# A change to a kernel

A Trainium2 kernel in raw Bass. Each change is traced through the code before it is run; then its result is given, and at the end why.

## The inputs

From the reference program:

~~~python
kernel_name = 'mk_macaron_d1_jaxref_r8_06abbe'
_drawn_inputs = setup_inputs
def setup_inputs(seed: int=0):
    np.random.seed(seed)
    _w = jnp.asarray
    def _L0_attn_setup():
        import jax, jax.numpy as jnp
        import numpy as np
        EMBED = 128
        HEADS = 16
        key = jax.random.key(seed)
        ks = jax.random.split(key, 6)
        N, S = (1, 512)
        half = EMBED // 2
        x = jax.random.normal(ks[0], (N, S, EMBED), dtype=jnp.float32)
        Wq = jax.random.normal(ks[1], (half, half), dtype=jnp.float32) * 0.02
        Wk = jax.random.normal(ks[2], (half, half), dtype=jnp.float32) * 0.02
        Wv = jax.random.normal(ks[3], (half, half), dtype=jnp.float32) * 0.02
        Wo = jax.random.normal(ks[4], (EMBED, half), dtype=jnp.float32) * 0.02
        bo = jnp.zeros((EMBED,), dtype=jnp.float32)
        return {'x': x, 'Wq': Wq, 'Wk': Wk, 'Wv': Wv, 'Wo': Wo, 'bo': bo}
    _L0_attn_in = _L0_attn_setup()
    def _L0_ffn_setup():
        import jax, jax.numpy as jnp
        import numpy as np
        E, TOP_K, D, H = (8, 2, 128, 256)
        B, S = (2, 256)
        key = jax.random.key(seed)
        ks = jax.random.split(key, 10)
        s = 0.02
        return {'x': jax.random.normal(ks[0], (B, S, D), dtype=jnp.float32), 'gate_w': jax.random.normal(ks[1], (E, D), dtype=jnp.float32) * s, 'gate_b': jnp.zeros((E,), dtype=jnp.float32), 'w0': jax.random.normal(ks[2], (E, H, D), dtype=jnp.float32) * s, 'b0': jnp.zeros((E, H), dtype=jnp.float32), 'w1': jax.random.normal(ks[3], (E, H, D), dtype=jnp.float32) * s, 'b1': jnp.zeros((E, H), dtype=jnp.float32), 'w2': jax.random.normal(ks[4], (E, D, H), dtype=jnp.float32) * s, 'b2': jnp.zeros((E, D), dtype=jnp.float32)}
    _L0_ffn_in = _L0_ffn_setup()
    _d = {'L0_attn_x': _L0_attn_in['x'], 'L0_attn_Wq': _L0_attn_in['Wq'], 'L0_attn_Wk': _L0_attn_in['Wk'], 'L0_attn_Wv': _L0_attn_in['Wv'], 'L0_attn_Wo': _L0_attn_in['Wo'], 'L0_attn_bo': _L0_attn_in['bo'], 'L0_ffn_gate_w': _L0_ffn_in['gate_w'], 'L0_ffn_gate_b': _L0_ffn_in['gate_b'], 'L0_ffn_w0': _L0_ffn_in['w0'], 'L0_ffn_b0': _L0_ffn_in['b0'], 'L0_ffn_w1': _L0_ffn_in['w1'], 'L0_ffn_b1': _L0_ffn_in['b1'], 'L0_ffn_w2': _L0_ffn_in['w2'], 'L0_ffn_b2': _L0_ffn_in['b2']}
    _x0 = _d['L0_attn_x']
    _d['L0_attn_x'] = jax.random.normal(jax.random.fold_in(jax.random.key(seed), 1), (16, 256, 128), dtype=_x0.dtype)
    del _x0
    return _d
def setup_inputs(seed=0):
    import zlib
    import numpy as np
    out = dict(_drawn_inputs(seed))
    spreads = {'L0_attn_bo': (0.0, 0.1),
     'L0_ffn_gate_b': (0.0, 0.1),
     'L0_ffn_b0': (0.0, 0.8),
     'L0_ffn_b1': (0.0, 0.8),
     'L0_ffn_b2': (0.0, 0.1)}
    factors = {'L0_attn_Wq': 8.0,
     'L0_attn_Wk': 8.0,
     'L0_attn_Wv': 8.0,
     'L0_attn_Wo': 8.0,
     'L0_ffn_w0': 8.0,
     'L0_ffn_w1': 8.0,
     'L0_ffn_w2': 7.903}
    for name, (base, spread) in spreads.items():
        noise = np.random.default_rng([zlib.crc32(name.encode()), seed]).standard_normal(out[name].shape)
        drawn = base * np.exp(spread * noise) if base else spread * noise
        out[name] = jnp.asarray(drawn.astype(out[name].dtype))
    for name, factor in factors.items():
        out[name] = (out[name] * factor).astype(out[name].dtype)
    return out
~~~

## The kernel

This version passes the check below. Parts that the changes do not touch are left out, as marked.

~~~python
from contextlib import ExitStack
import concourse.bass as bass
from concourse import mybir
ALU = mybir.AluOpType
ACT = mybir.ActivationFunctionType
AX = mybir.AxisListType
F32 = mybir.dt.float32
F32R = mybir.dt.float32r
BF16 = mybir.dt.bfloat16
U32 = mybir.dt.uint32
I32 = mybir.dt.int32
P = 128
NB, S = 16, 256
TOKENS = NB * S
TILES = TOKENS // P
E, HID = 8, 256
CH = HID // P
UNITS = E * CH
T = 512
TG = T // P
GROUPS = TOKENS // T
NH, DH, HALF = 16, 4, 64
EPS = 1e-5
SLOTS = 256
REGION = TOKENS + SLOTS
LISTED = (2 * TOKENS + E * (SLOTS - 1)) // SLOTS
SPARE = LISTED - 2 * TOKENS // SLOTS
ROWS = E * REGION + SPARE * SLOTS
LIMITS = TOKENS // SLOTS
W1H, W1L, W0H, W0L, W2H, W2L = (i * HID for i in range(6))
WCOLS = 6 * HID
B1, B0, B2, BCOLS = 0, CH, 2 * CH, 2 * CH + 1
def wait(eng, sem, value):
    if value > 0:
        eng.wait_ge(sem, value)
def macaron(nc, x, gate_wT, gate_b, w0T, b0T, w1T, b1T, w2T, b2, wqT, wkT, wvT, woT, bo, out):
    x_dram = x.rearrange("b (p j) d -> p b j d", j=2)
    out_dram = out.rearrange("b (p j) d -> p b j d", j=2)
    kq_dram = nc.dram_tensor("kq_pieces", [NB, 4, 2, HALF, S], BF16)
    x_rows = nc.dram_tensor("x_rows", [ROWS, P], F32)
    y_rows = nc.dram_tensor("y_rows", [LISTED * SLOTS, P], F32)
    with ExitStack() as ctx:
        def sb(name, shape, dt=F32):
            return ctx.enter_context(nc.sbuf_tensor(name, shape, dt))
        xs = sb("x_tokens", [P, TILES, P])
        ident = sb("ident", [P, P])
        identb = sb("identb", [P, P], BF16)
        before = sb("before", [P, P], BF16)
        ones = sb("ones", [P, P], BF16)
        w_table = sb("w_table", [P, E, WCOLS], F32R)
        b_table = sb("b_table", [P, E, BCOLS])
        wqk_hi, wqk_lo = sb("wqk_hi", [P, P], F32R), sb("wqk_lo", [P, P], F32R)
        wv_hi, wv_lo = sb("wv_hi", [P, HALF], F32R), sb("wv_lo", [P, HALF], F32R)
        wo_hi, wo_lo = sb("wo_hi", [P, P], F32R), sb("wo_lo", [P, P], F32R)
        gw_hl, gw_h0 = sb("gate_w_hi_lo", [P, 2 * E], F32R), sb("gate_w_hi_0", [P, 2 * E], F32R)
        gb = sb("gate_b_sb", [P, E])
        bo_sb = sb("bo_sb", [P, P])
        numbers_i = sb("numbers_i", [P, 98], I32)
        numbers = sb("numbers", [P, 98])
        neg_half = sb("neg_half", [P, TG])
        eps_sb = sb("eps_sb", [P, TG])
        zeros = sb("zeros", [P, 2 * P])
        ps = ctx.enter_context(nc.psum_tensor("ps", [P, 8, T], F32))
        const = dict(ident=ident, before=before, ones=ones, gw_hl=gw_hl, gw_h0=gw_h0, gb=gb, neg_half=neg_half,
                     eps=eps_sb, zeros=zeros, iota=numbers[:, 0:E], limit=numbers[:, 8:8 + LIMITS],
                     base=numbers[:, 24:24 + E], upto=numbers[:, 32:96], block=numbers[:, 96:97],
                     first_row=numbers[:, 97:98])
        route = router(nc, ctx, xs, const, ps, x_rows)
        blocks = experts(nc, ctx, route, const, w_table, b_table, ps, x_rows, y_rows)
        attn = attention(nc, ctx, xs, ident, identb, wqk_hi, wqk_lo, wv_hi, wv_lo, wo_hi, wo_lo, bo_sb,
                         eps_sb, neg_half, kq_dram, ps, route, blocks, y_rows)
        first_ffn(nc, ctx, xs, x_dram, const, numbers_i, numbers, identb, w_table, b_table,
                  dict(w0=w0T, w1=w1T, w2=w2T, b2=b2, wq=wqT, wk=wkT, wv=wvT, wo=woT, bo=bo, gate_w=gate_wT,
                       gate_b=gate_b, b0=b0T, b1=b1T),
                  (wqk_hi, wqk_lo, wv_hi, wv_lo, wo_hi, wo_lo, bo_sb), x_rows, route, blocks)
        attn["run"]()
        second_ffn(nc, ctx, xs, out_dram, y_rows, route, blocks)
def router(nc, c, xs, const, ps, x_rows):
    BANKS = ((6, 7), (2,))
    RX = 3
    def sb(n, shape, dt=F32):
        return c.enter_context(nc.sbuf_tensor(f"route_{n}", shape, dt))
    def sem(n):
        return c.enter_context(nc.semaphore(f"route_{n}"))
    stats, mv = sb("stats", [P, TG, 6]), sb("mv", [P, 2, TG, 2])
    vare, rstd = sb("vare", [P, TG]), sb("rstd", [P, 2, TG])
    xn = sb("xn", [P, RX, TG, P])
    x_hi, x_lo = sb("x_hi", [P, T], F32R), sb("x_lo", [P, T], F32R)
    pre, logits, top = sb("pre", [P, TG, E]), sb("logits", [P, TG, E]), sb("top", [P, TG, E])
# ... lines 90 to 97 left out
    over, blocks = sb("over", [P, E, LIMITS]), sb("blocks", [P, E])
    summed, ends = sb("summed", [P, E, E]), sb("ends", [P, E])
# ... lines 100 to 102 left out
    gaps, moved = sb("gaps", [P, GROUPS * 2 * TG, E]), sb("moved", [P, GROUPS * 2 * TG])
    y_at = sb("y_at", [P, 2, GROUPS, 2, TG], U32)
    listed, tail_row = sb("listed", [P, 2, 2], I32), sb("tail_row", [P, 2, E], I32)
    bn_done, stats_ready, rstd_step, xn_ready = sem("bn_done"), sem("stats_ready"), sem("rstd_step"), sem("xn_ready")
    xT_ready, xhi_done, xsplit_ready = sem("xT_ready"), sem("xhi_done"), sem("xsplit_ready")
    logits_ready, pre_done, logits_done = sem("logits_ready"), sem("pre_done"), sem("logits_done")
    top_done, diff_ready, index_done, topf_done = sem("top_done"), sem("diff_ready"), sem("index_done"), sem("topf_done")
# ... lines 110 to 118 left out
    def tile(g, t):
        return g % GROUPS * TG + t
    def begin(dve, turn):
        wait(dve, pos_ready, GROUPS * turn)
        nc.vector.memset(run[:, 0, :], 0.0).then_inc(run_ready, 1)
    def dve_stats(dve, g):
        wait(dve, rstd_step, 2 * (g - 1))
        for t in range(TG):
            i = nc.vector.bn_stats(stats[:, t, :], xs[:, tile(g, t), :])
        i.then_inc(bn_done, 1)
        dve.wait_ge(bn_done, g + 1)
        nc.vector.memset(spare[:, 0:1], 0.0)
        for t in range(TG):
            i = nc.vector.bn_aggr(mv[:, g % 2, t, :], stats[:, t, :])
        i.then_inc(stats_ready, 1)
    def pool_rstd(pool, g):
        pool.wait_ge(stats_ready, g + 1)
        wait(pool, xn_ready, g - 1)
        nc.gpsimd.tensor_tensor(vare[:], mv[:, g % 2, :, 1], const["eps"][:], ALU.add).then_inc(rstd_step, 1)
        pool.wait_ge(rstd_step, 2 * g + 1)
        nc.gpsimd.tensor_tensor(rstd[:, g % 2], vare[:], const["neg_half"][:], ALU.pow).then_inc(rstd_step, 1)
    def dve_norm(dve, g):
        dve.wait_ge(rstd_step, 2 * g + 2)
        wait(dve, xT_ready, g - RX + 1)
        wait(dve, sent[g % RX], 16 * 2 * TG * (g // RX))
        for t in range(TG):
            i = nc.vector.tensor_scalar(xn[:, g % RX, t, :], xs[:, tile(g, t), :], mv[:, g % 2, t, 0:1],
                                        rstd[:, g % 2, t:t + 1], ALU.subtract, ALU.mult)
        i.then_inc(xn_ready, 1)
    def pe_transpose(pe, g):
        pe.wait_ge(xn_ready, g + 1)
# ... lines 150 to 170 left out
        nc.vector.tensor_tensor(pre[:], two[:, :, 1], const["gb"][:].unsqueeze(1).broadcast_to([P, TG, E]),
                                ALU.add).then_inc(pre_done, 1)
# ... lines 173 to 199 left out
        nc.vector.tensor_tensor(pick[:, g % GROUPS], const["iota"].unsqueeze(1).unsqueeze(1).broadcast_to([P, 2, TG, E]), choice,
                                ALU.is_equal).then_inc(match_done, 1)
# ... lines 202 to 221 left out
    def dve_positions(dve, g):
# ... lines 223 to 225 left out
        dve.wait_ge(prod_done, g + 1)
        nc.vector.tensor_reduce(place[:], prod[:], AX.X, ALU.add).then_inc(place_done, 1)
        dve.wait_ge(place_done, g + 1)
        nc.vector.scalar_tensor_tensor(out=rows[:, :, g * TG:(g + 1) * TG], in0=top_f[:].rearrange("p t r -> p r t"),
                                       scalar=float(REGION), in1=place[:], op0=ALU.mult, op1=ALU.add).then_inc(rows_ready, 1)
    def pool_send(pool, g):
        pool.wait_ge(rows_ready, g + 1)
        for t in range(TG):
            for r in range(2):
                to = bass.IndirectOffsetOnAxis(ap=rows[:, r, g * TG + t:g * TG + t + 1], axis=0)
                nc.gpsimd.indirect_dma_start(out=x_rows[:, :], out_offset=to, in_=xn[:, g % RX, t, :],
                                             in_offset=None).then_inc(sent[g % RX], 16)
    def all_sent(eng, turn):
        for i in range(RX):
# ... lines 240 to 244 left out
        nc.vector.tensor_tensor(tail_row[:, turn], total, const["base"], ALU.add).then_inc(list_ready, 1)
# ... lines 246 to 265 left out
        nc.vector.scalar_tensor_tensor(out=closed[:], in0=ends[:], scalar=-float(SLOTS), in1=const["base"],
                                       op0=ALU.mult, op1=ALU.add).then_inc(list_step, 1)
# ... lines 268 to 270 left out
    def dve_find(dve, turn):
# ... lines 272 to 278 left out
        nc.vector.tensor_tensor(y_at[:, turn], own, moved[:].rearrange("p (g r t) -> p g r t", r=2, t=TG),
                                ALU.subtract).then_inc(found, 1)
    def y_offset(turn, tile, r):
        g, t = divmod(tile, TG)
        return bass.IndirectOffsetOnAxis(ap=y_at[:, turn, g, r, t:t + 1], axis=0)
    return dict(begin=begin, dve_stats=dve_stats, pool_rstd=pool_rstd, dve_norm=dve_norm, pe_transpose=pe_transpose,
                act_hi=act_hi, dve_lo=dve_lo, pe_logits=pe_logits, dve_top=dve_top, act_tanh=act_tanh,
                dve_weights=dve_weights, dve_pick=dve_pick, pe_positions=pe_positions, dve_positions=dve_positions,
                pool_send=pool_send, dve_list=dve_list, dve_find=dve_find, found=found, y_offset=y_offset, all_sent=all_sent, list_ready=list_ready, listed=listed,
                tail_row=tail_row, w12=w12)
def experts(nc, c, route, const, w_table, b_table, ps, x_rows, y_rows):
    XR, WR, AR, YR = 4, 4, 3, 3
    H1, H0, XT, Y, YT = (0, 1), (2, 3), 4, 5, 6
    AHEAD, Y_LAG, ROW_LAG = 2, 2, 3
    def sem(n):
        return c.enter_context(nc.semaphore(f"experts_{n}"))
# ... lines 295 to 301 left out
    def allocate(late, turn):
        def sb(n, shape, dt=F32):
            m[n] = late.enter_context(nc.sbuf_tensor(f"experts{turn}_{n}", shape, dt))
# ... lines 305 to 404 left out
    def dve_xlo(dve, j):
        dve.wait_ge(xhi_done, j + 1)
        nc.vector.tensor_tensor(m["x_lo"][:, j % 2, :], ps[:, XT, 0:SLOTS], m["x_hi"][:, j % 2, :].bitcast(F32),
                                ALU.subtract).then_inc(xlo_done, 1)
# ... lines 409 to 438 left out
    def sp(sp, turn):
# ... lines 440 to 447 left out
        for j in js:
# ... lines 449 to 454 left out
            if n in own:
                sp.wait_ge(rows_done, n + 1)
                i = n - own.start
                sp.dma_start(y_rows[i * SLOTS:(i + 1) * SLOTS, :].rearrange("(p i) d -> p i d", i=2), m["y_tokens"][:, n % YR]).then_inc(y_out[n % YR], 16)
    def all_out(eng, turn):
        for i in range(YR):
            eng.wait_ge(y_out[i], 16 * len(range(i, LISTED * (turn + 1), YR)))
    return dict(allocate=allocate, pe=pe, act=act, dve=dve, pool=pool, sp=sp, all_out=all_out)
def attention(nc, c, xs, ident, identb, wqk_hi, wqk_lo, wv_hi, wv_lo, wo_hi, wo_lo, bo_sb, eps_sb,
              neg_half, kq_dram, ps, route, blocks, y_rows):
    NJ = 4
    HG = NH // NJ
    KP, KM = 24, 27
    SCALE = float(P // NH) ** -0.5
    UR = NH
    SBK, O, MISC_A, MISC_B = (3, 4), 5, 6, 7
    SA = (0, 1) * 8
    def sb(n, shape, dt=F32):
        return c.enter_context(nc.sbuf_tensor(f"attn_{n}", shape, dt))
    def sem(n):
        return c.enter_context(nc.semaphore(f"attn_{n}"))
    YG = 4
    qa, ka, va = [], [], []
    ones_rows = sb("ones_rows", [3, S], BF16)
    stats, mv = sb("stats", [P, 2, 6]), sb("mv", [P, 2, 2])
    vare, rstd = sb("vare", [P, 2]), sb("rstd", [P, 2])
    xn = sb("xn", [P, 2, 2, HALF])
    xT = sb("xT", [P, S], F32R)
    kqp = sb("kqp", [P, 3, S], BF16)
    rem = sb("rem", [P, S])
    spare = sb("spare", [P, 1])
    yg = yw = y_sum = pt = nm = nmr = mp = mT = oT = rsum = otok = osp = oTs = None
    mp_zero, zeros_out, slot0_zeroed = sem("mp_zero"), sem("zeros_out"), sem("slot0_zeroed")
    zeroed, ones_made, ones_in, v_init = sem("zeroed"), sem("ones_made"), sem("ones_in"), sem("v_init")
    bn_done, stats_ready, rstd_step, xn_ready = sem("bn_done"), sem("stats_ready"), sem("rstd_step"), sem("xn_ready")
    xT_ready, xhi_done, xT_split = sem("xT_ready"), sem("xhi_done"), sem("xT_split")
    proj_ready, p0_done, v_copied = sem("proj_ready"), sem("p0_done"), sem("v_copied")
    rem_done, p1_done, pieces_ready = sem("rem_done"), sem("p1_done"), sem("pieces_ready")
# ... lines 493 to 500 left out
    gathered, scaled = [sem(f"gathered{i}") for i in range(YG)], sem("scaled")
    summed, combined = sem("summed"), sem("combined")
    def first(v, n=1):
        return v < n
    def valid(b):
        return 0 <= b < NB
    def run_steps(eng, step):
        for s in range(NB + 3):
            step(eng, s, s % 4)
    AT = dict(project=3, xT=8, mT=2, otok1=6, oTs=10, out=12, otok0=11, values3=1, values0=5)
    BATCH = dict(project=1, xT=2, mT=-1, otok1=-3, oTs=-3, out=-3, otok0=-2)
# ... lines 512 to 522 left out
        before = misc_uses(s - 1, bank)
# ... lines 524 to 528 left out
    ROUTE = 5
    def turn(s, k):
        g, odd = divmod(s - ROUTE, 2)
        return (g, odd * UR + k) if 0 <= g < GROUPS - 1 else (g, None)
# ... lines 533 to 592 left out
    MISC_OTOK = (MISC_A, MISC_B)
# ... lines 594 to 707 left out
                route["act_hi"](act, GROUPS + g)
            if u == 15:
                route["act_tanh"](act, GROUPS + g)
    def pool_rstd(pool, b):
        wait(pool, stats_ready, b + 1)
        nc.gpsimd.tensor_tensor(vare[:], mv[:, :, 1], eps_sb[:, 0:2], ALU.add).then_inc(rstd_step, 1)
        pool.wait_ge(rstd_step, 2 * b + 1)
        nc.gpsimd.tensor_tensor(rstd[:], vare[:], neg_half[:, 0:2], ALU.pow).then_inc(rstd_step, 1)
    def tiles(b):
        return xs[:, 2 * b:2 * b + 2, :]
    def pool_gather(pool, b):
        if b == 0:
            blocks["all_out"](pool, 0)
            pool.wait_ge(route["found"], 1)
        wait(pool, scaled, b - YG + 1)
        for t in range(2):
            for r in range(2):
                nc.gpsimd.indirect_dma_start(out=yg[:, b % YG, t, r, :], out_offset=None, in_=y_rows[:, :],
                                             in_offset=route["y_offset"](0, 2 * b + t, r)).then_inc(gathered[b % YG], 16)
    def pool_combine(pool, b):
        pool.wait_ge(gathered[b % YG], 16 * 4 * (b // YG + 1))
        wait(pool, summed, b)
        w = route["w12"][:, :, 2 * b:2 * b + 2].rearrange("p r t -> p t r").unsqueeze(3).broadcast_to([P, 2, 2, P])
        nc.gpsimd.tensor_tensor(yw[:], yg[:, b % YG], w, ALU.mult).then_inc(scaled, 1)
        pool.wait_ge(scaled, b + 1)
        wait(pool, combined, b)
        nc.gpsimd.tensor_tensor(y_sum[:], yw[:, :, 0], yw[:, :, 1], ALU.add).then_inc(summed, 1)
        pool.wait_ge(summed, b + 1)
        nc.gpsimd.tensor_tensor(tiles(b), tiles(b), y_sum[:], ALU.add).then_inc(combined, 1)
    def pool_bias(pool, b):
        wait(pool, xn_ready, b + 1)
        nc.gpsimd.tensor_tensor(tiles(b), tiles(b), bo_sb[:].unsqueeze(1).broadcast_to([P, 2, P]),
                                ALU.add).then_inc(bias_added, 1)
    def pool_olow(pool, b):
        wait(pool, ohi_done, b + 1)
        if not first(b):
            wait(pool, oTs_ready, b)
        nc.gpsimd.tensor_tensor(osp[:, :, 1, :], otok[:], osp[:, :, 0, :], ALU.subtract).then_inc(osp_ready, 1)
    def pool_piece2(pool, b):
        wait(pool, p1_done, b + 1)
        nc.gpsimd.tensor_tensor(kqp[:, 2, :], rem[:], kqp[:, 1, :], ALU.subtract).then_inc(pieces_ready, 1)
    def pool_values_init(pool, i):
        pool.memset(va[i][:], 0.0).then_inc(v_init, 1)
        pool.wait_ge(v_init, 2 * i + 1)
        pool.memset(va[i][:, :, :, DH:DH + 1], 1.0).then_inc(v_init, 1)
    def pool_slot_init(pool, i):
        pool.memset(qa[i].bitcast(U32), 0).then_inc(zeroed, 1)
        pool.memset(ka[i].bitcast(U32), 0).then_inc(zeroed, 1)
        pool_values_init(pool, i)
    def pool_step(pool, s, sl):
        if valid(s + 2):
            pool_rstd(pool, s + 2)
        g, u = turn(s, 0)
        if u == 0:
            route["pool_rstd"](pool, GROUPS + g)
        if valid(s + 1):
            pool_piece2(pool, s + 1)
        if first(s, 2):
            pool_slot_init(pool, s + 2)
        if valid(s + 2):
            pool_bias(pool, s + 2)
        if valid(s - 3):
            pool_olow(pool, s - 3)
        if valid(s + 3):
            pool_combine(pool, s + 3)
        if valid(s + 4):
            pool_gather(pool, s + 4)
        if u == UR:
            route["pool_send"](pool, GROUPS + g)
    def dve_route_stats(dve, g):
        dve.wait_ge(x_updated, 2 * g + 2)
        if g == 0:
            route["begin"](dve, 1)
        route["dve_stats"](dve, GROUPS + g)
    def dve_stats(dve, b):
        dve.wait_ge(combined, b + 1)
        if not first(b):
            wait(dve, xn_ready, b)
        for j in range(2):
            i = nc.vector.bn_stats(stats[:, j, :], xs[:, 2 * b + j, :])
        i.then_inc(bn_done, 1)
        wait(dve, bn_done, b + 1)
        nc.vector.memset(spare[:], 0.0)
        for j in range(2):
            i = nc.vector.bn_aggr(mv[:, j, :], stats[:, j, :])
        i.then_inc(stats_ready, 1)
    def dve_norm(dve, b):
        wait(dve, rstd_step, 2 * b + 2)
        if not first(b):
            wait(dve, xT_ready, b)
        for j in range(2):
            i = nc.vector.tensor_scalar(xn[:, j], xs[:, 2 * b + j, 0:HALF].unsqueeze(1).broadcast_to([P, 2, HALF]),
                                        mv[:, j, 0:1], rstd[:, j:j + 1], ALU.subtract, ALU.mult)
        i.then_inc(xn_ready, 1)
    def dve_xlo(dve, b):
        wait(dve, xhi_done, b + 1)
        nc.vector.tensor_tensor(xT[HALF:P, :], ps[HALF:P, MISC_A, 0:S], xT[HALF:P, :].bitcast(F32),
                                ALU.subtract).then_inc(xT_split, 1)
# ... lines 806 to 924 left out
    def sp_step(sp, s, sl):
        if valid(s - 1):
            sp_max(sp, s - 1, (sl - 1) % 4)
        if valid(s + 1):
            sp_pieces(sp, s + 1)
            sp_operands(sp, s + 1, (sl + 1) % 4)
# ... lines 931 to 949 left out
        dve_norm(dve, 1)
        dve_xlo(dve, 1)
    def pool_before(pool):
        pool_gather(pool, 0)
        pool_gather(pool, 1)
        pool_values_init(pool, 0)
        pool_combine(pool, 0)
        pool_rstd(pool, 0)
        pool_gather(pool, 2)
        pool_combine(pool, 1)
        pool_rstd(pool, 1)
        pool_gather(pool, 3)
        pool_piece2(pool, 0)
        pool_bias(pool, 0)
        pool_bias(pool, 1)
        pool_combine(pool, 2)
        pool_slot_init(pool, 1)
    def sp_before(sp):
        sp.wait_ge(slot0_zeroed, 2)
        zero_rows = kq_dram[:, 3, 0].rearrange("b (d h) t -> b d (h t)", d=DH)[:, 0:KM - KP]
        sp.dma_start(zero_rows.rearrange("b d n -> d b n"), qa[0][0:(KM - KP)].rearrange("p h t -> p (h t)").unsqueeze(1).broadcast_to([KM - KP, NB, NH * S])).then_inc(zeros_out, 16)
        sp.wait_ge(zeros_out, 16)
        sp.wait_ge(ones_made, 1)
        sp_step(sp, -1, 3)
    LAST = 2 * GROUPS - 1
    def run():
        nonlocal yg, yw, y_sum, pt, nm, nmr, mp, mT, oT, rsum, otok, osp, oTs
        with ExitStack() as late:
            def sb(n, shape, dt=F32):
                return late.enter_context(nc.sbuf_tensor(f"attn_{n}", shape, dt))
            for i in range(4):
                qa.append(sb(f"qa{i}", [P, NH, S], BF16)[:])
                ka.append(sb(f"ka{i}", [P, NH, S], BF16)[:])
                va.append(sb(f"va{i}", [P, 2, NH, 32]))
            pt = sb("pt", [P, 2, NJ, 2 * S])
            nm = sb("nm", [P, 2, NH])
            nmr = sb("nmr", [P, 2, NH])
            mp = sb("mp", [P, 2, 8, NH], BF16)
            mT = sb("mT", [3 * NH, S], BF16)
            oT = sb("oT", [P, 2 * S])
            rsum = sb("rsum", [P, 2, 2, NJ])
            otok = sb("otok", [P, 2, HALF])
            osp = sb("osp", [P, 2, 2, HALF])
            oTs = sb("oTs", [P, S], F32R)
            yg = sb("yg", [P, YG, 2, 2, P])
            yw = sb("yw", [P, 2, 2, P])
            y_sum = sb("y_sum", [P, 2, P])
            block = late.enter_context(nc.Block())
            @block.tensor
            def _(pe):
                pe_before(pe)
                run_steps(pe, pe_step)
                route["pe_transpose"](pe, LAST)
                route["pe_logits"](pe, LAST)
                route["pe_positions"](pe, LAST)
            @block.scalar
            def _(act):
                act_before(act)
                run_steps(act, act_step)
                route["act_hi"](act, LAST)
                route["act_tanh"](act, LAST)
            @block.gpsimd
            def _(pool):
                pool_before(pool)
                run_steps(pool, pool_step)
                route["pool_rstd"](pool, LAST)
                route["pool_send"](pool, LAST)
            @block.vector
            def _(dve):
                dve_before(dve)
                run_steps(dve, dve_step)
                dve_route_stats(dve, GROUPS - 1)
                route["dve_norm"](dve, LAST)
                route["dve_lo"](dve, LAST)
                route["dve_top"](dve, LAST)
                route["dve_pick"](dve, LAST)
                route["dve_weights"](dve, LAST)
                route["dve_positions"](dve, LAST)
                route["dve_list"](dve, 1)
            @block.sync
            def _(sp):
                sp_before(sp)
                for s in range(NB + 3):
                    sp_step(sp, s, s % 4)
    return dict(run=run)
def first_ffn(nc, c, xs, x_dram, const, numbers_i, numbers, identb, w_table, b_table, dram, attn_weights, x_rows,
              route, blocks):
    wqk_hi, wqk_lo, wv_hi, wv_lo, wo_hi, wo_lo, bo_sb = attn_weights
    ident, gw_hl, gw_h0, zeros = const["ident"], const["gw_hl"], const["gw_h0"], const["zeros"]
    PIECE = E // 2
    with ExitStack() as late:
        def sb(name, shape, dt=F32):
            return late.enter_context(nc.sbuf_tensor(f"first_{name}", shape, dt))
        def sem(name):
            return c.enter_context(nc.semaphore(f"first_{name}"))
# ... lines 1045 to 1053 left out
        const_made, ident_step, before_step, iota_made = sem("const_made"), sem("ident_step"), sem("before_step"), sem("iota_made")
# ... lines 1055 to 1080 left out
        def _(pe):
            pe.wait_ge(ident_step, 2)
            route["pe_transpose"](pe, 0)
            pe.wait_ge(gate_split, 1)
            for g in range(GROUPS):
                route["pe_logits"](pe, g)
                if g + 1 < GROUPS:
                    route["pe_transpose"](pe, g + 1)
                if g == 0:
                    pe.wait_ge(copies_done, 2)
                route["pe_positions"](pe, g)
            pe.wait_ge(lo_done, len(parts))
            blocks["pe"](pe, 0)
        @block.scalar
        def _(act):
            act.dma_start(x_group(0), x_dram[:, 0:2]).then_inc(x_loaded[0], 16)
            act.dma_start(staged_gw[:], dram["gate_w"]).then_inc(gate_loaded, 16)
            act.dma_start(const["gb"][:], dram["gate_b"].partition_broadcast(P)).then_inc(gate_loaded, 16)
            act.wait_ge(gate_loaded, 32)
            act.wait_ge(empty_made, 1)
            nc.scalar.activation(gw_hl[:, 0:E], staged_gw[:], ACT.Copy).then_inc(gate_hi, 1)
            nc.scalar.activation(gw_h0[:, 0:E], staged_gw[:], ACT.Copy).then_inc(gate_hi, 1)
            nc.scalar.activation(gw_h0[:, E:2 * E], empty[:], ACT.Copy).then_inc(gate_hi, 1)
            route["act_hi"](act, 0)
            for g in range(GROUPS):
                if g + 1 < GROUPS:
                    route["act_hi"](act, g + 1)
                route["act_tanh"](act, g)
                for i in split(g) if g else ():
                    act_split(act, i)
            act.wait_ge(b_loaded, 48)
            for i, at in ((0, B0), (1, B1)):
                nc.scalar.activation(b_table[:, :, at:at + CH], staged_b[:, i].rearrange("p (e k) -> p e k", k=CH),
                                     ACT.Copy).then_inc(b_copied, 1)
            blocks["act"](act, 0)
        @block.gpsimd
        def _(pool):
            nc.gpsimd.memset(ident[:], 0.0).then_inc(ident_step, 1)
            nc.gpsimd.memset(before_f[:], 1.0).then_inc(before_step, 1)
            pool.wait_ge(ident_step, 1)
            nc.gpsimd.affine_select(out=ident[:], in_=ident[:], compare_op=ALU.not_equal, fill=1.0, base=0,
                                    pattern=[[-1, P]], channel_multiplier=1).then_inc(ident_step, 1)
            pool.wait_ge(const_made, 3)
            route["pool_rstd"](pool, 0)
            pool.wait_ge(before_step, 1)
            nc.gpsimd.affine_select(out=before_f[:], in_=before_f[:], compare_op=ALU.is_gt, fill=0.0, base=0,
                                    pattern=[[1, P]], channel_multiplier=-1).then_inc(before_step, 1)
            for cols, pattern, step in ((slice(0, 8), [[1, E]], 0), (slice(8, 24), [[SLOTS, LIMITS]], 0),
                                        (slice(24, 32), [[REGION, E]], 0), (slice(32, 96), [[1, E], [-1, E]], 0),
                                        (slice(96, 97), [[0, 1]], 1), (slice(97, 98), [[0, 1]], SLOTS)):
                nc.gpsimd.iota(numbers_i[:, cols], pattern=pattern, base=0, channel_multiplier=step).then_inc(iota_made, 1)
            route["pool_rstd"](pool, 1)
            for g in range(GROUPS):
                route["pool_send"](pool, g)
                if g + 2 < GROUPS:
                    route["pool_rstd"](pool, g + 2)
            pool.wait_ge(lo_done, len(parts))
            pool.wait_ge(b_copied, 2)
            pool.wait_ge(b_loaded, 48)
            blocks["pool"](pool, 0)
        @block.vector
        def _(dve):
            nc.vector.memset(const["neg_half"][:], -0.5).then_inc(const_made, 1)
            nc.vector.memset(const["eps"][:], EPS).then_inc(const_made, 1)
            nc.vector.memset(empty[:], 0.0).then_inc(empty_made, 1)
            nc.vector.memset(zeros[:], 0.0).then_inc(zeros_made, 1)
            nc.vector.memset(ones_f[:], 1.0).then_inc(const_made, 1)
            dve.wait_ge(x_loaded[0], 16)
            route["begin"](dve, 0)
            route["dve_stats"](dve, 0)
            route["dve_norm"](dve, 0)
            dve.wait_ge(gate_hi, 3)
            nc.vector.tensor_tensor(gw_hl[:, E:2 * E], staged_gw[:], gw_hl[:, 0:E].bitcast(F32),
                                    ALU.subtract).then_inc(gate_split, 1)
            dve.wait_ge(x_loaded[1], 16)
            route["dve_stats"](dve, 1)
            route["dve_lo"](dve, 0)
            dve.wait_ge(iota_made, 6)
            nc.vector.tensor_copy(numbers[:], numbers_i[:]).then_inc(numbers_done, 1)
            dve.wait_ge(before_step, 2)
            nc.vector.tensor_copy(const["before"][:], before_f[:]).then_inc(copies_done, 1)
            dve.wait_ge(const_made, 3)
            nc.vector.tensor_copy(const["ones"][:], ones_f[:]).then_inc(copies_done, 1)
            dve.wait_ge(ident_step, 2)
            nc.vector.tensor_copy(identb[:], ident[:]).then_inc(copies_done, 1)
            dve.wait_ge(numbers_done, 1)
            nc.vector.tensor_scalar(const["upto"], const["upto"], 0.0, None, ALU.is_ge).then_inc(upto_done, 1)
            route["dve_norm"](dve, 1)
            for g in range(GROUPS):
                route["dve_top"](dve, g)
                if g + 2 < GROUPS:
                    dve.wait_ge(x_loaded[g + 2], 16)
                    route["dve_stats"](dve, g + 2)
                route["dve_pick"](dve, g)
                if g + 1 < GROUPS:
                    route["dve_lo"](dve, g + 1)
                route["dve_positions"](dve, g)
                if g + 2 < GROUPS:
                    route["dve_norm"](dve, g + 2)
                route["dve_weights"](dve, g)
                for i in split(g) if 0 < g < GROUPS - 1 else ():
                    dve_split(dve, i)
            dve.wait_ge(upto_done, 1)
            route["dve_list"](dve, 0)
            for i in split(GROUPS - 1):
                dve_split(dve, i)
            route["dve_find"](dve, 0)
            blocks["dve"](dve, 0)
        @block.sync
        def _(sp):
            for g in range(1, GROUPS):
                sp.dma_start(x_group(g), x_dram[:, 2 * g:2 * g + 2]).then_inc(x_loaded[g], 16)
            for i in range(6):
                w, half = divmod(i, 2)
                cols = slice(half * PIECE * HID, (half + 1) * PIECE * HID)
                sp.dma_start(staged[:, w, cols], dram[("w1", "w0", "w2")[w]][:, cols]).then_inc(w_loaded[i], 16)
            for i, name in enumerate(("b0", "b1")):
                sp.dma_start(staged_b[:, i], dram[name]).then_inc(b_loaded, 16)
            with nc.allow_non_contiguous_dma("one element a partition"):
                sp.dma_start(b_table[:, :, B2:B2 + 1], dram["b2"].rearrange("e (d o) -> d e o", o=1)).then_inc(b_loaded, 16)
            sp.dma_start(bo_sb[:], dram["bo"].partition_broadcast(P)).then_inc(attn_loaded, 16)
            for dst, name in ((wqk_f[0:HALF, 0:HALF], "wk"), (wqk_f[HALF:P, 0:HALF], "wk"),
                              (wqk_f[0:HALF, HALF:P], "wq"), (wqk_f[HALF:P, HALF:P], "wq"),
                              (wv_f[0:HALF, :], "wv"), (wv_f[HALF:P, :], "wv"),
                              (wo_f[0:HALF, :], "wo"), (wo_f[HALF:P, :], "wo")):
                sp.dma_start(dst, dram[name]).then_inc(attn_loaded, 16)
            sp.wait_ge(zeros_made, 1)
            sp.dma_start(x_rows[E * REGION:ROWS, :].rearrange("(s p i) d -> p s (i d)", p=P, i=2),
                         zeros[:].unsqueeze(1).broadcast_to([P, SPARE, 2 * P])).then_inc(zeros_out, 16)
            sp.wait_ge(zeros_out, 16)
            blocks["sp"](sp, 0)
def second_ffn(nc, c, xs, out_dram, y_rows, route, blocks):
    with ExitStack() as late:
        y = late.enter_context(nc.sbuf_tensor("second_y", [P, TILES, 2, P], F32))
        gathered = [c.enter_context(nc.semaphore(f"second_gathered{g}")) for g in range(GROUPS)]
        half_done = c.enter_context(nc.semaphore("second_half_done"))
        x_done = c.enter_context(nc.semaphore("second_x_done"))
        stored = c.enter_context(nc.semaphore("second_stored"))
        blocks["allocate"](late, 1)
        block = late.enter_context(nc.Block())
        @block.tensor
        def _(pe):
            blocks["pe"](pe, 1)
        @block.scalar
        def _(act):
            blocks["act"](act, 1)
        @block.gpsimd
        def _(pool):
            blocks["pool"](pool, 1)
            blocks["all_out"](pool, 1)
            pool.wait_ge(route["found"], 2)
            for b in range(NB):
                for t in range(2):
                    for r in range(2):
                        tile = 2 * b + t
                        nc.gpsimd.indirect_dma_start(out=y[:, tile, r, :], out_offset=None, in_=y_rows[:, :],
                                                     in_offset=route["y_offset"](1, tile, r)).then_inc(gathered[b // 2], 16)
        @block.vector
        def _(dve):
            route["dve_find"](dve, 1)
            blocks["dve"](dve, 1)
            for b in range(NB):
                dve.wait_ge(gathered[b // 2], 16 * 8)
                for r, done in ((0, half_done), (1, x_done)):
                    for tile in (2 * b, 2 * b + 1):
                        i = nc.vector.scalar_tensor_tensor(out=xs[:, tile, :], in0=y[:, tile, r, :],
                                                           scalar=route["w12"][:, r, TILES + tile:TILES + tile + 1], in1=xs[:, tile, :],
                                                           op0=ALU.mult, op1=ALU.add)
                    i.then_inc(done, 1)
                    if r == 0:
                        dve.wait_ge(half_done, b + 1)
        @block.sync
        def _(sp):
            blocks["sp"](sp, 1)
            for b in range(NB):
                sp.wait_ge(x_done, b + 1)
                sp.dma_start(out_dram[:, b], xs[:, 2 * b:2 * b + 2, :]).then_inc(stored, 16)
            sp.wait_ge(stored, 16 * NB)
def kernel(L0_attn_x, L0_attn_Wq, L0_attn_Wk, L0_attn_Wv, L0_attn_Wo, L0_attn_bo, L0_ffn_gate_w,
# ... lines 1260 to 1264 left out
    def np32(a):
        return np.asarray(a)
    def head_minor(w):
        return np32(w).reshape(NH, DH, HALF).transpose(1, 0, 2).reshape(HALF, HALF)
# ... lines 1269 to 1286 left out
    aps = {k: nc.dram_tensor(k, v.shape, F32, kind="ExternalInput").ap() for k, v in arrays.items()}
    out = nc.dram_tensor("out", (NB, S, P), F32, kind="ExternalOutput").ap()
# ... lines 1289 to 1292 left out
~~~

## The check

Each version is built for the chip and then run in the instruction-level simulator with its race detector on. The run must end, and the outputs must be finite and agree with the reference within bounds. A version can fail by a data race, a semaphore race, a deadlock, NaN or inf, wrong values, a read of memory that it has not written, or a refusal by the build. The simulator fills memory that was never written with NaN and refuses most reads of bytes that still belong to an earlier tile. The race detector takes semaphore waits and drains, with what follows from them, as order. Queue order serves between TensorE's matmuls and transposes, except in the row-tile case below; on another engine it does not order a compute instruction's write after an earlier compute instruction's read, whatever the distance. It also counts as data races, when nothing orders them, two engines on one PSUM bank and 32-partition quadrant, reads included; two matmuls from different row tiles of one tiling mode into one bank and quadrant; and two Pool instructions in which different Q7 cores both read or both write the same 16 partitions, the cores being counted from each operand's start partition. A wait on an engine's compute instruction covers its earlier compute instructions. Most reads of SBUF or PSUM bytes last written under another tensor's name are refused, padding included.

## Change 1, to the kernel above

~~~diff
--- before.py
+++ after.py
@@ -57,18 +57,16 @@
         bo_sb = sb("bo_sb", [P, P])
         numbers_i = sb("numbers_i", [P, 98], I32)
         numbers = sb("numbers", [P, 98])
+        zeros = sb("zeros", [P, 2 * P])
         neg_half = sb("neg_half", [P, TG])
-        eps_sb = sb("eps_sb", [P, TG])
-        zeros = sb("zeros", [P, 2 * P])
         ps = ctx.enter_context(nc.psum_tensor("ps", [P, 8, T], F32))
-        const = dict(ident=ident, before=before, ones=ones, gw_hl=gw_hl, gw_h0=gw_h0, gb=gb, neg_half=neg_half,
-                     eps=eps_sb, zeros=zeros, iota=numbers[:, 0:E], limit=numbers[:, 8:8 + LIMITS],
+        const = dict(ident=ident, before=before, ones=ones, gw_hl=gw_hl, gw_h0=gw_h0, gb=gb, neg_half=neg_half, zeros=zeros, iota=numbers[:, 0:E], limit=numbers[:, 8:8 + LIMITS],
                      base=numbers[:, 24:24 + E], upto=numbers[:, 32:96], block=numbers[:, 96:97],
                      first_row=numbers[:, 97:98])
         route = router(nc, ctx, xs, const, ps, x_rows)
         blocks = experts(nc, ctx, route, const, w_table, b_table, ps, x_rows, y_rows)
         attn = attention(nc, ctx, xs, ident, identb, wqk_hi, wqk_lo, wv_hi, wv_lo, wo_hi, wo_lo, bo_sb,
-                         eps_sb, neg_half, kq_dram, ps, route, blocks, y_rows)
+                         neg_half, kq_dram, ps, route, blocks, y_rows)
         first_ffn(nc, ctx, xs, x_dram, const, numbers_i, numbers, identb, w_table, b_table,
                   dict(w0=w0T, w1=w1T, w2=w2T, b2=b2, wq=wqT, wk=wkT, wv=wvT, wo=woT, bo=bo, gate_w=gate_wT,
                        gate_b=gate_b, b0=b0T, b1=b1T),
@@ -77,13 +75,13 @@
         second_ffn(nc, ctx, xs, out_dram, y_rows, route, blocks)
 def router(nc, c, xs, const, ps, x_rows):
     BANKS = ((6, 7), (2,))
-    RX = 3
+    RX = 4
     def sb(n, shape, dt=F32):
         return c.enter_context(nc.sbuf_tensor(f"route_{n}", shape, dt))
     def sem(n):
         return c.enter_context(nc.semaphore(f"route_{n}"))
     stats, mv = sb("stats", [P, TG, 6]), sb("mv", [P, 2, TG, 2])
-    vare, rstd = sb("vare", [P, TG]), sb("rstd", [P, 2, TG])
+    vare, rstd = sb("vare", [P, 2, TG]), sb("rstd", [P, 2, TG])
     xn = sb("xn", [P, RX, TG, P])
     x_hi, x_lo = sb("x_hi", [P, T], F32R), sb("x_lo", [P, T], F32R)
     pre, logits, top = sb("pre", [P, TG, E]), sb("logits", [P, TG, E]), sb("top", [P, TG, E])
@@ -103,7 +101,8 @@
     gaps, moved = sb("gaps", [P, GROUPS * 2 * TG, E]), sb("moved", [P, GROUPS * 2 * TG])
     y_at = sb("y_at", [P, 2, GROUPS, 2, TG], U32)
     listed, tail_row = sb("listed", [P, 2, 2], I32), sb("tail_row", [P, 2, E], I32)
-    bn_done, stats_ready, rstd_step, xn_ready = sem("bn_done"), sem("stats_ready"), sem("rstd_step"), sem("xn_ready")
+    bn_done, stats_ready, vare_ready = sem("bn_done"), sem("stats_ready"), sem("vare_ready")
+    rstd_done, xn_ready = sem("rstd_done"), sem("xn_ready")
     xT_ready, xhi_done, xsplit_ready = sem("xT_ready"), sem("xhi_done"), sem("xsplit_ready")
     logits_ready, pre_done, logits_done = sem("logits_ready"), sem("pre_done"), sem("logits_done")
     top_done, diff_ready, index_done, topf_done = sem("top_done"), sem("diff_ready"), sem("index_done"), sem("topf_done")
@@ -122,7 +121,7 @@
         wait(dve, pos_ready, GROUPS * turn)
         nc.vector.memset(run[:, 0, :], 0.0).then_inc(run_ready, 1)
     def dve_stats(dve, g):
-        wait(dve, rstd_step, 2 * (g - 1))
+        wait(dve, rstd_done, g - 1)
         for t in range(TG):
             i = nc.vector.bn_stats(stats[:, t, :], xs[:, tile(g, t), :])
         i.then_inc(bn_done, 1)
@@ -131,14 +130,14 @@
         for t in range(TG):
             i = nc.vector.bn_aggr(mv[:, g % 2, t, :], stats[:, t, :])
         i.then_inc(stats_ready, 1)
+        dve.wait_ge(stats_ready, g + 1)
+        nc.vector.tensor_scalar(vare[:, g % 2], mv[:, g % 2, :, 1], EPS, None, ALU.add).then_inc(vare_ready, 1)
     def pool_rstd(pool, g):
-        pool.wait_ge(stats_ready, g + 1)
+        pool.wait_ge(vare_ready, g + 1)
         wait(pool, xn_ready, g - 1)
-        nc.gpsimd.tensor_tensor(vare[:], mv[:, g % 2, :, 1], const["eps"][:], ALU.add).then_inc(rstd_step, 1)
-        pool.wait_ge(rstd_step, 2 * g + 1)
-        nc.gpsimd.tensor_tensor(rstd[:, g % 2], vare[:], const["neg_half"][:], ALU.pow).then_inc(rstd_step, 1)
+        nc.gpsimd.tensor_tensor(rstd[:, g % 2], vare[:, g % 2], const["neg_half"][:], ALU.pow).then_inc(rstd_done, 1)
     def dve_norm(dve, g):
-        dve.wait_ge(rstd_step, 2 * g + 2)
+        dve.wait_ge(rstd_done, g + 1)
         wait(dve, xT_ready, g - RX + 1)
         wait(dve, sent[g % RX], 16 * 2 * TG * (g // RX))
         for t in range(TG):
@@ -228,9 +227,9 @@
         dve.wait_ge(place_done, g + 1)
         nc.vector.scalar_tensor_tensor(out=rows[:, :, g * TG:(g + 1) * TG], in0=top_f[:].rearrange("p t r -> p r t"),
                                        scalar=float(REGION), in1=place[:], op0=ALU.mult, op1=ALU.add).then_inc(rows_ready, 1)
-    def pool_send(pool, g):
+    def pool_send(pool, g, ts=range(TG)):
         pool.wait_ge(rows_ready, g + 1)
-        for t in range(TG):
+        for t in ts:
             for r in range(2):
                 to = bass.IndirectOffsetOnAxis(ap=rows[:, r, g * TG + t:g * TG + t + 1], axis=0)
                 nc.gpsimd.indirect_dma_start(out=x_rows[:, :], out_offset=to, in_=xn[:, g % RX, t, :],
@@ -281,7 +280,7 @@
     def y_offset(turn, tile, r):
         g, t = divmod(tile, TG)
         return bass.IndirectOffsetOnAxis(ap=y_at[:, turn, g, r, t:t + 1], axis=0)
-    return dict(begin=begin, dve_stats=dve_stats, pool_rstd=pool_rstd, dve_norm=dve_norm, pe_transpose=pe_transpose,
+    return dict(begin=begin, pool_rstd=pool_rstd, dve_stats=dve_stats, dve_norm=dve_norm, pe_transpose=pe_transpose,
                 act_hi=act_hi, dve_lo=dve_lo, pe_logits=pe_logits, dve_top=dve_top, act_tanh=act_tanh,
                 dve_weights=dve_weights, dve_pick=dve_pick, pe_positions=pe_positions, dve_positions=dve_positions,
                 pool_send=pool_send, dve_list=dve_list, dve_find=dve_find, found=found, y_offset=y_offset, all_sent=all_sent, list_ready=list_ready, listed=listed,
@@ -460,7 +459,7 @@
         for i in range(YR):
             eng.wait_ge(y_out[i], 16 * len(range(i, LISTED * (turn + 1), YR)))
     return dict(allocate=allocate, pe=pe, act=act, dve=dve, pool=pool, sp=sp, all_out=all_out)
-def attention(nc, c, xs, ident, identb, wqk_hi, wqk_lo, wv_hi, wv_lo, wo_hi, wo_lo, bo_sb, eps_sb,
+def attention(nc, c, xs, ident, identb, wqk_hi, wqk_lo, wv_hi, wv_lo, wo_hi, wo_lo, bo_sb,
               neg_half, kq_dram, ps, route, blocks, y_rows):
     NJ = 4
     HG = NH // NJ
@@ -483,10 +482,11 @@
     kqp = sb("kqp", [P, 3, S], BF16)
     rem = sb("rem", [P, S])
     spare = sb("spare", [P, 1])
-    yg = yw = y_sum = pt = nm = nmr = mp = mT = oT = rsum = otok = osp = oTs = None
+    yg = pt = nm = nmr = mp = mT = oT = rsum = otok = osp = oTs = None
     mp_zero, zeros_out, slot0_zeroed = sem("mp_zero"), sem("zeros_out"), sem("slot0_zeroed")
     zeroed, ones_made, ones_in, v_init = sem("zeroed"), sem("ones_made"), sem("ones_in"), sem("v_init")
-    bn_done, stats_ready, rstd_step, xn_ready = sem("bn_done"), sem("stats_ready"), sem("rstd_step"), sem("xn_ready")
+    bn_done, stats_ready, rstd_done, xn_ready = sem("bn_done"), sem("stats_ready"), sem("rstd_done"), sem("xn_ready")
+    vare_ready = sem("vare_ready")
     xT_ready, xhi_done, xT_split = sem("xT_ready"), sem("xhi_done"), sem("xT_split")
     proj_ready, p0_done, v_copied = sem("proj_ready"), sem("p0_done"), sem("v_copied")
     rem_done, p1_done, pieces_ready = sem("rem_done"), sem("p1_done"), sem("pieces_ready")
@@ -708,32 +708,28 @@
                 route["act_hi"](act, GROUPS + g)
             if u == 15:
                 route["act_tanh"](act, GROUPS + g)
-    def pool_rstd(pool, b):
-        wait(pool, stats_ready, b + 1)
-        nc.gpsimd.tensor_tensor(vare[:], mv[:, :, 1], eps_sb[:, 0:2], ALU.add).then_inc(rstd_step, 1)
-        pool.wait_ge(rstd_step, 2 * b + 1)
-        nc.gpsimd.tensor_tensor(rstd[:], vare[:], neg_half[:, 0:2], ALU.pow).then_inc(rstd_step, 1)
     def tiles(b):
         return xs[:, 2 * b:2 * b + 2, :]
-    def pool_gather(pool, b):
-        if b == 0:
+    def pool_gather(pool, b, t):
+        if b == t == 0:
             blocks["all_out"](pool, 0)
             pool.wait_ge(route["found"], 1)
-        wait(pool, scaled, b - YG + 1)
-        for t in range(2):
-            for r in range(2):
-                nc.gpsimd.indirect_dma_start(out=yg[:, b % YG, t, r, :], out_offset=None, in_=y_rows[:, :],
-                                             in_offset=route["y_offset"](0, 2 * b + t, r)).then_inc(gathered[b % YG], 16)
+        wait(pool, combined, b - YG + 1)
+        for r in range(2):
+            nc.gpsimd.indirect_dma_start(out=yg[:, b % YG, t, r, :], out_offset=None, in_=y_rows[:, :],
+                                         in_offset=route["y_offset"](0, 2 * b + t, r)).then_inc(gathered[b % YG], 16)
     def pool_combine(pool, b):
+        y = yg[:, b % YG]
         pool.wait_ge(gathered[b % YG], 16 * 4 * (b // YG + 1))
-        wait(pool, summed, b)
         w = route["w12"][:, :, 2 * b:2 * b + 2].rearrange("p r t -> p t r").unsqueeze(3).broadcast_to([P, 2, 2, P])
-        nc.gpsimd.tensor_tensor(yw[:], yg[:, b % YG], w, ALU.mult).then_inc(scaled, 1)
+        nc.gpsimd.tensor_tensor(y, y, w, ALU.mult).then_inc(scaled, 1)
         pool.wait_ge(scaled, b + 1)
-        wait(pool, combined, b)
-        nc.gpsimd.tensor_tensor(y_sum[:], yw[:, :, 0], yw[:, :, 1], ALU.add).then_inc(summed, 1)
+        nc.gpsimd.tensor_tensor(y[:, :, 0], y[:, :, 0], y[:, :, 1], ALU.add).then_inc(summed, 1)
         pool.wait_ge(summed, b + 1)
-        nc.gpsimd.tensor_tensor(tiles(b), tiles(b), y_sum[:], ALU.add).then_inc(combined, 1)
+        nc.gpsimd.tensor_tensor(tiles(b), tiles(b), y[:, :, 0], ALU.add).then_inc(combined, 1)
+    def pool_rstd(pool, b):
+        pool.wait_ge(vare_ready, b + 1)
+        nc.gpsimd.tensor_tensor(rstd[:], vare[:], neg_half[:, 0:2], ALU.pow).then_inc(rstd_done, 1)
     def pool_bias(pool, b):
         wait(pool, xn_ready, b + 1)
         nc.gpsimd.tensor_tensor(tiles(b), tiles(b), bo_sb[:].unsqueeze(1).broadcast_to([P, 2, P]),
@@ -755,25 +751,29 @@
         pool.memset(ka[i].bitcast(U32), 0).then_inc(zeroed, 1)
         pool_values_init(pool, i)
     def pool_step(pool, s, sl):
-        if valid(s + 2):
-            pool_rstd(pool, s + 2)
+        if valid(s + 4):
+            pool_gather(pool, s + 4, 0)
         g, u = turn(s, 0)
         if u == 0:
             route["pool_rstd"](pool, GROUPS + g)
+        if valid(s + 2):
+            pool_rstd(pool, s + 2)
         if valid(s + 1):
             pool_piece2(pool, s + 1)
+        if valid(s + 4):
+            pool_gather(pool, s + 4, 1)
         if first(s, 2):
             pool_slot_init(pool, s + 2)
+        if valid(s - 3):
+            pool_olow(pool, s - 3)
         if valid(s + 2):
             pool_bias(pool, s + 2)
-        if valid(s - 3):
-            pool_olow(pool, s - 3)
         if valid(s + 3):
             pool_combine(pool, s + 3)
-        if valid(s + 4):
-            pool_gather(pool, s + 4)
+        if u == 0 and g > 0:
+            route["pool_send"](pool, GROUPS + g - 1, range(TG // 2, TG))
         if u == UR:
-            route["pool_send"](pool, GROUPS + g)
+            route["pool_send"](pool, GROUPS + g, range(TG // 2))
     def dve_route_stats(dve, g):
         dve.wait_ge(x_updated, 2 * g + 2)
         if g == 0:
@@ -791,8 +791,10 @@
         for j in range(2):
             i = nc.vector.bn_aggr(mv[:, j, :], stats[:, j, :])
         i.then_inc(stats_ready, 1)
+        dve.wait_ge(stats_ready, b + 1)
+        nc.vector.tensor_scalar(vare[:], mv[:, :, 1], EPS, None, ALU.add).then_inc(vare_ready, 1)
     def dve_norm(dve, b):
-        wait(dve, rstd_step, 2 * b + 2)
+        dve.wait_ge(rstd_done, b + 1)
         if not first(b):
             wait(dve, xT_ready, b)
         for j in range(2):
@@ -950,18 +952,21 @@
         dve_norm(dve, 1)
         dve_xlo(dve, 1)
     def pool_before(pool):
-        pool_gather(pool, 0)
-        pool_gather(pool, 1)
         pool_values_init(pool, 0)
+        for b in range(2):
+            for t in range(2):
+                pool_gather(pool, b, t)
         pool_combine(pool, 0)
         pool_rstd(pool, 0)
-        pool_gather(pool, 2)
+        pool_gather(pool, 2, 0)
+        pool_gather(pool, 2, 1)
         pool_combine(pool, 1)
         pool_rstd(pool, 1)
-        pool_gather(pool, 3)
         pool_piece2(pool, 0)
         pool_bias(pool, 0)
         pool_bias(pool, 1)
+        pool_gather(pool, 3, 0)
+        pool_gather(pool, 3, 1)
         pool_combine(pool, 2)
         pool_slot_init(pool, 1)
     def sp_before(sp):
@@ -973,7 +978,7 @@
         sp_step(sp, -1, 3)
     LAST = 2 * GROUPS - 1
     def run():
-        nonlocal yg, yw, y_sum, pt, nm, nmr, mp, mT, oT, rsum, otok, osp, oTs
+        nonlocal yg, pt, nm, nmr, mp, mT, oT, rsum, otok, osp, oTs
         with ExitStack() as late:
             def sb(n, shape, dt=F32):
                 return late.enter_context(nc.sbuf_tensor(f"attn_{n}", shape, dt))
@@ -992,8 +997,6 @@
             osp = sb("osp", [P, 2, 2, HALF])
             oTs = sb("oTs", [P, S], F32R)
             yg = sb("yg", [P, YG, 2, 2, P])
-            yw = sb("yw", [P, 2, 2, P])
-            y_sum = sb("y_sum", [P, 2, P])
             block = late.enter_context(nc.Block())
             @block.tensor
             def _(pe):
@@ -1013,6 +1016,7 @@
                 pool_before(pool)
                 run_steps(pool, pool_step)
                 route["pool_rstd"](pool, LAST)
+                route["pool_send"](pool, LAST - 1, range(TG // 2, TG))
                 route["pool_send"](pool, LAST)
             @block.vector
             def _(dve):
@@ -1120,7 +1124,7 @@
             pool.wait_ge(ident_step, 1)
             nc.gpsimd.affine_select(out=ident[:], in_=ident[:], compare_op=ALU.not_equal, fill=1.0, base=0,
                                     pattern=[[-1, P]], channel_multiplier=1).then_inc(ident_step, 1)
-            pool.wait_ge(const_made, 3)
+            pool.wait_ge(const_made, 2)
             route["pool_rstd"](pool, 0)
             pool.wait_ge(before_step, 1)
             nc.gpsimd.affine_select(out=before_f[:], in_=before_f[:], compare_op=ALU.is_gt, fill=0.0, base=0,
@@ -1131,9 +1135,10 @@
                 nc.gpsimd.iota(numbers_i[:, cols], pattern=pattern, base=0, channel_multiplier=step).then_inc(iota_made, 1)
             route["pool_rstd"](pool, 1)
             for g in range(GROUPS):
-                route["pool_send"](pool, g)
+                route["pool_send"](pool, g, range(TG // 2))
                 if g + 2 < GROUPS:
                     route["pool_rstd"](pool, g + 2)
+                route["pool_send"](pool, g, range(TG // 2, TG))
             pool.wait_ge(lo_done, len(parts))
             pool.wait_ge(b_copied, 2)
             pool.wait_ge(b_loaded, 48)
@@ -1141,7 +1146,6 @@
         @block.vector
         def _(dve):
             nc.vector.memset(const["neg_half"][:], -0.5).then_inc(const_made, 1)
-            nc.vector.memset(const["eps"][:], EPS).then_inc(const_made, 1)
             nc.vector.memset(empty[:], 0.0).then_inc(empty_made, 1)
             nc.vector.memset(zeros[:], 0.0).then_inc(zeros_made, 1)
             nc.vector.memset(ones_f[:], 1.0).then_inc(const_made, 1)
@@ -1159,7 +1163,7 @@
             nc.vector.tensor_copy(numbers[:], numbers_i[:]).then_inc(numbers_done, 1)
             dve.wait_ge(before_step, 2)
             nc.vector.tensor_copy(const["before"][:], before_f[:]).then_inc(copies_done, 1)
-            dve.wait_ge(const_made, 3)
+            dve.wait_ge(const_made, 2)
             nc.vector.tensor_copy(const["ones"][:], ones_f[:]).then_inc(copies_done, 1)
             dve.wait_ge(ident_step, 2)
             nc.vector.tensor_copy(identb[:], ident[:]).then_inc(copies_done, 1)
~~~

### Trace

1. Diff in order:
- `macaron`: `zeros` moves before `neg_half`; `eps_sb` and `const["eps"]` go.
- `router`: `RX` 3 to 4; `vare` becomes [P, 2, TG]; `rstd_step` becomes `vare_ready` and `rstd_done`; the epsilon add moves from Pool to DVE; `pool_send` takes a range `ts`.
- `attention`: same split of `rstd_step`; `yw` and `y_sum` go; `pool_gather` takes `t` and waits on `combined`; `pool_combine` works in place in `yg`.
- `pool_step`, `pool_before`: new orders; sends are halved.
- `first_ffn`: `const_made` waits drop from 3 to 2, the eps memset goes, sends are split around `pool_rstd`.

2. Names and operands. `vare_ready` and `rstd_done` are created in both functions. The new DVE line is `tensor_scalar(vare[:, g % 2], mv[:, g % 2, :, 1], EPS, None, ALU.add)`, the form already used for `upto`. Shapes are [P, 4] against [P, 4], and [P, 2] against [P, 2] in attention. All operands are fp32 SBUF, legal for DVE. An immediate adds the same value that the eps tensor held. Left-out lines could still name `eps_sb` or `rstd_step`; nothing printed does.

3. `const_made`. Two increments remain: `neg_half`, then `ones_f`. Pool waits for 2 before reading `neg_half`; DVE waits for 2 before copying `ones_f`. The counts match. Left-out lines 1055 to 1080 are not guessed at.

4. Router statistics, g = 0, 1, 2, 15. For g = 0, bn_aggr raises `stats_ready` to 1, DVE waits for 1, writes `vare[:, 0]` and raises `vare_ready` to 1. Pool waits for 1, writes `rstd[:, 0]`, and `rstd_done` is 1. `dve_norm(0)` waits for 1. For g = 2, `vare[:, 0]` is rewritten: is Pool's read from g = 0 over? `dve_stats(2)` waits for `rstd_done` 1, which is `pool_rstd(0)`. For g = 15 the wait is 14, covering g = 13 on slot 1. Closed at each trip.

5. Other reuse in the same place. `mv[:, g % 2]` was read by `dve_norm(g-2)`, an earlier DVE instruction; the wait on `bn_done` g + 1 stands before bn_aggr and covers it. `stats` is rewritten at g + 1 after bn_aggr of g read it; the new wait on `stats_ready` g + 1 orders that directly. `rstd[:, g % 2]` is rewritten only after `xn_ready` g - 1, so `dve_norm(g-2)` has ended.

6. Attention statistics with the single `vare`. `dve_stats(b)` for b > 0 waits for `xn_ready` b, hence `dve_norm(b-1)`, which waited for `rstd_done` b, hence Pool's read of `vare` at b - 1. At b = 1: `xn_ready` 1, `rstd_done` 1. At b = 15: 15 and 15. Pool's write of `rstd` at b follows `vare_ready` b + 1, itself after `xn_ready` b. Both directions hold.

7. `xn` with four slots. At g = 4 the norm waits for `xT_ready` 1 and `sent[0]` at 16*8*1 = 128, the eight sends of group 0. At g = 15 it waits for `xT_ready` 12 and `sent[3]` at 384, groups 3, 7 and 11. No group 15 send can be issued before that norm, so only one set of increments can meet the wait. The construction of `sent` and the body of `all_sent` are partly left out; the printed loop of `all_sent` runs over `range(RX)`.

8. Split sends. In `first_ffn`, each g sends t = 0, 1, then runs `pool_rstd(g+2)`, then sends t = 2, 3. Can the middle one block? `pool_rstd(g+2)` needs DVE's `dve_stats(g+2)`, which stands before `dve_positions(g)`, already reached through `rows_ready`. In attention, u is 0 at s = 5, 7, ..., 17 with g = 0..6, and u is UR at s = 6, ..., 18. First halves go out for groups 8..14, second halves at u = 0 for 8..13, and after the steps `LAST - 1` = 14, then 15 whole. Every group sends 8.

9. Gather and combine. `gather(4, 0)` opens step 0 and waits for `combined` 1; `pool_before` ran combine 0, 1 and 2. At s = 11, gather 15 waits for `combined` 12, and combine 11 ran at step 8. `gathered[b % 4]` gets 64 per batch; combine 0 waits for 64, combine 4 for 128, combine 15 for 256. The next gather's increments follow the previous combine on that semaphore, so no ambiguity arises.

10. In-place arithmetic. The multiply reads and writes the same elements of `yg[:, b % 4]`. The sum waits for `scaled`, writes `y[:, :, 0]`; the last add waits for `summed`. The gather that overwrites the slot waits for `combined`, after the last read. The dropped waits guarded `yw` and `y_sum`, now gone. Combine b + 1 uses another slot. All operands start at partition 0, so Q7 cores keep their own partitions.

11. `pool_values_init(0)` now precedes `blocks["all_out"](pool, 0)`. Could `va[0]` overlap `y_tokens`, still being read by a y store? `va[0]` takes late offsets 16384 to 20480, after `qa0` and `ka0` of 8192 bytes each. `staged` alone holds 3*2048*4 = 24576 bytes. The order of first-phase allocations and `allocate` are left out, so the overlap cannot be formed. `second_ffn` allocates its own buffer before calling `allocate`; the same habit would put `staged` under `va[0]`, and its readers end with the first block. An open risk, not a finding.

12. `pool_step` order. Route `pool_rstd` now comes before attention's `pool_rstd(s+2)`. At s = 5 Pool waits for `dve_route_stats(0)`, which needs `x_updated` 2, batches 0 and 1. The final step 18 handles batch 15 as s - 3, so batch 1 belongs to step 4. A cycle would need DVE to run attention's `dve_norm(7)` before the route statistics; `dve_step` is left out, so this stays unproven. `pool_olow(s-3)` before `pool_bias(s+2)` would need ohi of the older batch to depend on the newer bias, which no printed line shows.

13. Space. The router gains 2048 bytes for `xn` plus a little for `vare`; attention's late part loses 3072. That phase shrinks by about 1 KiB. The expert phases grow by about 2 KiB and their totals cannot be formed. Semaphores grow by one in route, one in attention and one in `sent` if that list follows `RX`.

14. Weighing. No printed line shows a fault. The riskiest new access is the DMA into `yg` after in-place use, closed by `wait(pool, combined, b - YG + 1)`. Among what remains are the unseen DVE order in step 12, a hang if wrong, and the unseen layout in step 11, a race if wrong. The forecast is that the version passes.

Verdict before the run: it passes the check (chance of passing: 77 in 100).

### Result

The version passed the check.

## Why change 1 passed

A near version was refused by the build:

~~~text
AssertionError: ran out of SBUF while allocating tensor attn_y_sum (dt.float32[128, 2, 128]); need 1024B, have 416B (base=228928, top=229344)
  line 1271, in kernel: macaron(nc, **aps, out=out)
  line 73, in macaron: attn["run"]()
  line 985, in run: y_sum = sb("y_sum", [P, 2, P])
  line 968, in sb: return late.enter_context(nc.sbuf_tensor(f"attn_{n}", shape, dt))
~~~

From that version to this one (the hunks that bear on the fault; 18 others are left out):

~~~diff
--- before.py
+++ after.py
@@ -476,8 +483,9 @@
     rem = sb("rem", [P, S])
     spare = sb("spare", [P, 1])
-    yg = yw = y_sum = pt = nm = nmr = mp = mT = oT = rsum = otok = osp = oTs = None
+    yg = pt = nm = nmr = mp = mT = oT = rsum = otok = osp = oTs = None
     mp_zero, zeros_out, slot0_zeroed = sem("mp_zero"), sem("zeros_out"), sem("slot0_zeroed")
     zeroed, ones_made, ones_in, v_init = sem("zeroed"), sem("ones_made"), sem("ones_in"), sem("v_init")
     bn_done, stats_ready, rstd_done, xn_ready = sem("bn_done"), sem("stats_ready"), sem("rstd_done"), sem("xn_ready")
+    vare_ready = sem("vare_ready")
     xT_ready, xhi_done, xT_split = sem("xT_ready"), sem("xhi_done"), sem("xT_split")
     proj_ready, p0_done, v_copied = sem("proj_ready"), sem("p0_done"), sem("v_copied")
@@ -707,18 +715,20 @@
             blocks["all_out"](pool, 0)
             pool.wait_ge(route["found"], 1)
-        wait(pool, scaled, b - YG + 1)
+        wait(pool, combined, b - YG + 1)
         for r in range(2):
             nc.gpsimd.indirect_dma_start(out=yg[:, b % YG, t, r, :], out_offset=None, in_=y_rows[:, :],
                                          in_offset=route["y_offset"](0, 2 * b + t, r)).then_inc(gathered[b % YG], 16)
     def pool_combine(pool, b):
+        y = yg[:, b % YG]
         pool.wait_ge(gathered[b % YG], 16 * 4 * (b // YG + 1))
-        wait(pool, summed, b)
         w = route["w12"][:, :, 2 * b:2 * b + 2].rearrange("p r t -> p t r").unsqueeze(3).broadcast_to([P, 2, 2, P])
-        nc.gpsimd.tensor_tensor(yw[:], yg[:, b % YG], w, ALU.mult).then_inc(scaled, 1)
+        nc.gpsimd.tensor_tensor(y, y, w, ALU.mult).then_inc(scaled, 1)
         pool.wait_ge(scaled, b + 1)
-        wait(pool, combined, b)
-        nc.gpsimd.tensor_tensor(y_sum[:], yw[:, :, 0], yw[:, :, 1], ALU.add).then_inc(summed, 1)
+        nc.gpsimd.tensor_tensor(y[:, :, 0], y[:, :, 0], y[:, :, 1], ALU.add).then_inc(summed, 1)
         pool.wait_ge(summed, b + 1)
-        nc.gpsimd.tensor_tensor(tiles(b), tiles(b), y_sum[:], ALU.add).then_inc(combined, 1)
+        nc.gpsimd.tensor_tensor(tiles(b), tiles(b), y[:, :, 0], ALU.add).then_inc(combined, 1)
+    def pool_rstd(pool, b):
+        pool.wait_ge(vare_ready, b + 1)
+        nc.gpsimd.tensor_tensor(rstd[:], vare[:], neg_half[:, 0:2], ALU.pow).then_inc(rstd_done, 1)
     def pool_bias(pool, b):
         wait(pool, xn_ready, b + 1)
@@ -963,5 +979,5 @@
     LAST = 2 * GROUPS - 1
     def run():
-        nonlocal yg, yw, y_sum, pt, nm, nmr, mp, mT, oT, rsum, otok, osp, oTs
+        nonlocal yg, pt, nm, nmr, mp, mT, oT, rsum, otok, osp, oTs
         with ExitStack() as late:
             def sb(n, shape, dt=F32):
@@ -982,6 +998,4 @@
             oTs = sb("oTs", [P, S], F32R)
             yg = sb("yg", [P, YG, 2, 2, P])
-            yw = sb("yw", [P, 2, 2, P])
-            y_sum = sb("y_sum", [P, 2, P])
             block = late.enter_context(nc.Block())
             @block.tensor
~~~

SBUF space in the attention phase decides this, by the code's shapes and the build message. `RX = 4` adds one `xn` slot, TG*P*4 = 2048 bytes a partition, and that buffer lives through all phases. The near version also had `yw` (2048 bytes) and `y_sum` (1024 bytes). Its build stopped at `y_sum`: "need 1024B, have 416B (base=228928, top=229344)", 608 bytes short with `yw` already placed.

This version drops both tensors and computes in place: `nc.gpsimd.tensor_tensor(y, y, w, ALU.mult)`, then the sum into `y[:, :, 0]`. From the near version's base, 228928 - 2048 = 226880; the hunks that would show whether the near version had `neg_half` and the two `vare` buffers are left out, but even if it lacked all three they add only 16 + 32 + 8 bytes before any padding, giving 226936, some 2400 bytes below the top. Against the passing kernel the phase changes, before any padding, by 2048 - 3072 = -1024 bytes, since `eps_sb` (16) balances the larger `vare`.

The in-place form moves the slot's last read to the final add, and the gather's guard moves with it: `wait(pool, combined, b - YG + 1)`, where `scaled` stood before. Keeping `scaled` there is not run; by the code the order would then rest on other waits, since `pool_combine(b + 1)` waits for its own `scaled` before the gather that refills the slot of batch b, and that wait covers the earlier Pool adds. The wait on `combined` states the order directly. The `scaled` and `summed` waits order the three in-place instructions.

On a chip. No chip run of this version is shown, and a pass in the simulator leaves that open.

The trace in hindsight. The forecast was right. Step 13 decided the space: xn gains 2048 bytes, the late part loses 3072, so the attention phase shrinks by about 1 KiB and fits where the passing kernel fitted. Steps 9 and 10 closed the in-place reuse of `yg` through `combined`. Step 11 rested on a guess at the left-out allocation order, and step 12 on the left-out `dve_step`; the run ended without a race or a hang, which settles both doubts under the simulator. The growth of the expert phases, left without a total in step 13, is also settled, since the build found room.

To carry over. When a ring that lives through all phases gains a slot, balance its bytes against what the fullest phase frees; when scratch tensors go because the work moves in place, check that the refill of the slot waits for the last in-place read and not the first.
